# A change to a kernel

A Trainium2 kernel in raw Bass. Each change is traced through the code before it is run; then its result is given, and at the end why.

## The inputs

From the reference program:

~~~python
kernel_name = 'mk_gnn_resnorm_d4_gnn_r32_6e6a53'
~~~

The reference program's inputs, by name, type and shape:

~~~text
x: float32 [3125, 16]
src: int32 [103125]
dst: int32 [103125]
edge_attr_16: float32 [103125, 16]
edge_attr_8: float32 [103125, 8]
edge_type_230: int32 [103125]
edge_type_8: int32 [103125]
node_vec1: float32 [3125, 1]
L1_gnn_W1: float32 [8, 16, 32]
L1_gnn_root1: float32 [16, 32]
L1_gnn_b1: float32 [32]
L1_gnn_W2: float32 [8, 32, 16]
L1_gnn_root2: float32 [32, 16]
L1_gnn_b2: float32 [16]
L2_gnn_rel_weight: float32 [230, 16, 16]
L2_gnn_loop_weight: float32 [16, 16]
L2_gnn_rel_emb: float32 [230, 16]
L3_gnn_W_msg_tp: float32 [16, 8, 16]
L3_gnn_W_msg_lin: float32 [16, 16]
L3_gnn_W_upd_tp: float32 [16, 16, 16]
L3_gnn_W_upd_lin: float32 [16, 16]
~~~

## The kernel

This version passes the check below. Parts that the changes do not touch are left out, as marked.

~~~python
from contextlib import ExitStack
import concourse.bass as bass
from concourse import mybir
F32 = mybir.dt.float32
BF16 = mybir.dt.bfloat16
I32 = mybir.dt.int32
ALU = mybir.AluOpType
ACT = mybir.ActivationFunctionType
AX_X = mybir.AxisListType.X
RMAX = bass.bass_isa.ReduceOp.max
P = 128
N_NODES = 3125
N_EDGES = 103125
NW = -(-N_NODES // P)
T = -(-N_EDGES // P)
G = 13
NG = T // G
assert T % G == 0 and NG % 2 == 0
RUN = 3
RUNS = -(-G // RUN)
D = 16
R1 = 8
H1 = 32
R2 = 230
A8 = 8
BANK = 512
WIDE = NW * R1 * D
BN = P // R1
NB = P * NW // BN
BW = P // BN
F = D + 1
BANK_B = BANK // F - 1
BANKS_B = -(-NB // BANK_B)
SUMS_B = BANKS_B * BANK_B
SHIFT = P - BN
MOVE = SUMS_B * F
TAB = R2 * D
CH = (TAB + D) // 8
LAST_TAB = TAB - 7 * CH
K1 = D + 1
KX = 3 * K1
KS = 2 * KX
C = 0.01
EPS = 1e-6
MIN_NORM = 1e-10
BALL_EPS = 1e-5
LN_EPS = 1e-5
MAXN = (1.0 - BALL_EPS) / 0.1
SMALL_ATANH = 0.2
SUB = [(0, 7), (7, G)]
def build(nc, x, dst, src, tile_first, attr16, attr8, rel230, rel8, w1, root1, b1, w2, root2, b2,
          relw, loopw, relemb, wmsg, wmlin, wupd, wulin, out):
    x_table = nc.dram_tensor("x_table", [P * NW, D], F32, kind="Internal").ap()
    y_table = nc.dram_tensor("y_table", [P * NW * R1, D], F32, kind="Internal").ap()
    t_table = nc.dram_tensor("t_table", [P * NW * R2, D], F32, kind="Internal").ap()
    z_table = nc.dram_tensor("z_table", [P * NW, D], F32, kind="Internal").ap()
    ctx = ExitStack()
    with ctx:
        def sb(name, shape, dt=F32):
            return ctx.enter_context(nc.sbuf_tensor(name, shape, dt))
        def sem(name):
            return ctx.enter_context(nc.semaphore(name))
# ... lines 63 to 65 left out
        dst_blk = sb("dst_blk", [P, T])
        src_lane = sb("src_lane", [P, T])
        src_win = sb("src_win", [P, T])
        src_row = sb("src_row", [P, T])
        dst_row = sb("dst_row", [P, T])
        gather_row = sb("gather_row", [P, T], I32)
        first_off = sb("first_off", [P, NG, RUNS], I32)
        big = sb("big", [P, T * D])
        weights_big = sb("weights_big", [P, TAB + D])
        moving = sb("moving", [P, 2, MOVE])
        hot_lane = sb("hot_lane", [P, 2, G, P])
        rows = sb("rows", [P, 2, G, D])
        row_index = sb("row_index", [P, 2, G], I32)
        hot_small = sb("hot_small", [P, G * NW])
        hot_wide = sb("hot_wide", [P, NB])
        sq_e = sb("sq_e", [P, G, D])
        msg = sb("msg", [P, 2, G, D + 1])
        col = {n: sb("e_" + n, [P, G]) for n in ("ss", "ssc", "z", "t", "rz", "u", "a", "q", "f")}
        count = sb("count", [P, 2 * P])
        select = sb("select", [P, R1 + 1, P + SHIFT])
        lane = sb("lane", [P, P])
        part = sb("part", [P, 1])
# ... lines 88 to 104 left out
        xc = sb("xc", [P, NW, D])
        na = sb("na", [P, NW, D])
        nb = sb("nb", [P, NW, D])
# ... lines 108 to 117 left out
        acc = ctx.enter_context(nc.psum_tensor("acc", [P, 7 * BANK], F32))
        misc = ctx.enter_context(nc.psum_tensor("misc", [P, BANK], F32))
# ... lines 120 to 133 left out
        attr8_sb = big[:, 0:T * A8].rearrange("p (t d) -> p t d", d=A8)
        outer_e = [big[:, T * A8 + s * G * P:T * A8 + (s + 1) * G * P] for s in range(2)]
        outer_T = [weights_big[:, s * G * P:(s + 1) * G * P].rearrange("p (k e) -> p k e", e=P) for s in range(2)]
        int_a = moving[:, 0, 0:T].bitcast(I32)
        int_b = moving[:, 0, T:2 * T].bitcast(I32)
        int_c = moving[:, 0, 2 * T:3 * T].bitcast(I32)
        int_d = moving[:, 0, 3 * T:4 * T].bitcast(I32)
        int_e = moving[:, 1, 0:T].bitcast(I32)
        int_t = moving[:, 1, T:2 * T].bitcast(I32)
        flt_w = moving[:, 1, 2 * T:3 * T]
        flt_t = moving[:, 1, 3 * T:4 * T]
# ... lines 145 to 167 left out
        s_landed = {ph: [sem(f"rows_landed_{ph}_{s}") for s in range(2)] for ph in ("l1a", "l1b", "l2", "l3")}
        PH = ("l0", "l1a", "l1b", "l2", "l3")
# ... lines 170 to 183 left out
        s_outer = sem("outer_ready")
# ... lines 185 to 187 left out
        s_silu = sem("message_silu_ready")
        s_out = sem("output_ready")
        s_done = sem("output_stored")
        block = ctx.enter_context(nc.Block())
        def pairs(eng, body, peel=2):
            for g in range(peel):
                body(g, g % 2, g // 2)
            with eng.Fori(peel // 2, NG // 2) as i:
                body(2 * i, 0, i)
                body(2 * i + 1, 1, i)
        def windows(eng, body):
            body(0, 0, 0)
            body(1, 1, 0)
            with eng.Fori(1, NW // 2) as i:
                body(2 * i, 0, i)
                body(2 * i + 1, 1, i)
            body(NW - 1, 0, NW // 2)
        def later(g):
            return not isinstance(g, int) or g >= 2
        def not_first(g):
            return not isinstance(g, int) or g >= 1
        def at(g):
            return bass.ds(g * G, G)
        COLUMNS = {"l0": F, "l1a": D, "l1b": D, "l2": F}
        means_b = moving[:, 1, 0:NB * D].rearrange("p (b d) -> p b d", d=D)
# ... lines 213 to 219 left out
        def _(sp):
            for to, frm in ((int_a, dst), (int_b, src), (int_c, rel8), (int_d, rel230),
                            (int_e, tile_first.partition_broadcast(P))):
                sp.dma_start(to, frm).then_inc(s_edges, 16)
            sp.dma_start(xin[:, :, :].rearrange("p w d -> p (w d)"), x).then_inc(s_edges, 16)
            sp.dma_start(big[:, :], attr16).then_inc(s_attr16, 16)
            sp.wait_ge(s_consts, 1)
            for to, frm in ((w1_sb[:, :], w1), (root1_sb[0:D, :], root1), (root1_sb[D:D + 1, :], b1),
                            (w2_sb[0:H1, 0:R1 * D], w2), (w2_sb[0:H1, R1 * D:], root2),
                            (w2_sb[H1:H1 + 1, R1 * D:], b2),
# ... lines 230 to 232 left out
                            (wupd_sb[:, 0, :], wupd[0:P, :]), (wupd_sb[:, 1, :], wupd[P:2 * P, :]),
                            (wulin_sb[:, :], wulin)):
                sp.dma_start(to, frm).then_inc(s_weights, 16)
            sp.wait_ge(s_table, 1)
            sp.dma_start(x_table.rearrange("(p w) d -> p (w d)", p=P),
                         xc[:, :, :].rearrange("p w d -> p (w d)")).then_inc(s_written, 16)
            sp.wait_ge(s_wsplit, 3)
            for q in range(6):
                sp.dma_start(w_high_mid[q * K1:(q + 1) * K1, :], w_part[q // 3]).then_inc(s_wstack, 16)
            for q in range(3):
                sp.dma_start(w_low[q * K1:(q + 1) * K1, :], w_part[2]).then_inc(s_wstack, 16)
            sp.wait_ge(s_table, 2)
            sp.dma_start(y_table.rearrange("(p w) d -> p (w d)", p=P), moving[:, 0, 0:WIDE]).then_inc(s_written, 16)
            t_rows = t_table.rearrange("(p w r) d -> p w (r d)", p=P, w=NW)
            def store(w, s, i):
                sp.wait_ge(s_ev_a, 4 * (w + 1))
                sp.wait_ge(s_ev_v, 4 * (w + 1))
                sp.dma_start(t_rows[:, bass.ds(w, 1), :], stage[s][:, None, :]).then_inc(s_tabst[s], 16)
            windows(sp, store)
            sp.wait_ge(s_tabst[0], 16 * (NW // 2 + 1))
            sp.wait_ge(s_tabst[1], 16 * (NW // 2))
            sp.dma_start(big[:, 0:T * A8], attr8).then_inc(s_attr8, 16)
            sp.wait_ge(s_table, 3)
            sp.dma_start(z_table.rearrange("(p w) d -> p (w d)", p=P),
                         xc[:, :, :].rearrange("p w d -> p (w d)")).then_inc(s_written, 16)
            sp.wait_ge(s_out, 1)
            sp.dma_start(out, xc[:, :, :].rearrange("p w d -> p (w d)")).then_inc(s_done, 16)
            sp.wait_ge(s_done, 16)
        @block.gpsimd
        def _(pool):
# ... lines 263 to 265 left out
            nc.gpsimd.iota(part[:, :], [[0, 1]], base=0, channel_multiplier=1,
                           allow_small_or_imprecise_dtypes=True).then_inc(s_iota, 1)
            pool.wait_ge(s_violation, 1)
            nc.gpsimd.partition_all_reduce(flag[:, 1:2], flag[:, 0:1], P, RMAX).then_inc(s_allviol, 1)
            def gather(n, ph, table):
                def group(g, s, i):
                    if later(g):
                        pool.wait_ge(s_ready[ph] if ph != "l3" else s_outer, g - 1)
                        pool.wait_ge(s_landed[ph][s], 16 * G * i)
                    nc.gpsimd.tensor_copy(row_index[:, s, :], gather_row[:, at(g)]).then_inc(s_staged, 1)
                    pool.wait_ge(s_staged, n * NG + g + 1)
                    pool.sem_inc(s_seen, 1)
                    for k in range(G):
                        nc.gpsimd.indirect_dma_start(
                            out=rows[:, s, k, :], out_offset=None, in_=table,
                            in_offset=bass.IndirectOffsetOnAxis(ap=row_index[:, s, k:k + 1], axis=0),
                        ).then_inc(s_landed[ph][s], 16)
                pairs(pool, group)
                pool.wait_ge(s_landed[ph][0], 16 * G * NG // 2)
                pool.wait_ge(s_landed[ph][1], 16 * G * NG // 2)
            pool.wait_ge(s_index, 1)
            pool.wait_ge(s_written, 16)
            gather(0, "l1a", x_table)
            pool.wait_ge(s_index, 2)
            pool.wait_ge(s_written, 32)
            gather(1, "l1b", y_table)
# ... lines 292 to 334 left out
            def last_layer(g, s, i):
                if later(g):
                    act.wait_ge(s_mps, g - 1)
                act.wait_ge(s_trans, g + 1)
                for c in range(0, G, 4):
                    n = min(4, G - c)
                    last = nc.scalar.copy(outer_T[s][:, c:c + n, :].rearrange("p k e -> p (k e)"),
                                          zt_ps[:, c * P:(c + n) * P])
                last.then_inc(s_outT, 1)
                act.wait_ge(s_mps, g + 1)
                if later(g):
                    act.wait_ge(s_ready["l3"], 2 * (g - 1))
                nc.scalar.activation(msg[:, s, :, 0:D], m_ps[s].rearrange("p (k d) -> p k d", d=D), ACT.Silu,
                                     scale=float((D * A8) ** -0.5)).then_inc(s_silu, 1)
# ... lines 349 to 353 left out
        def _(dve):
            V = nc.vector
            steps = [0]
            asked = [0]
            def link(ins):
                steps[0] += 1
                ins.then_inc(s_dve, 1)
                dve.wait_ge(s_dve, steps[0])
# ... lines 362 to 384 left out
            def bits(to, ids, op, n):
                link(V.tensor_scalar(int_t, ids, n, None, op))
                link(V.tensor_copy(to, int_t))
            SHR = ALU.arith_shift_right
            bits(dst_key[:, :], int_a, ALU.bitwise_and, BN - 1)
            bits(dst_blk[:, :], int_a, SHR, BN.bit_length() - 1)
            bits(flt_w, int_e, SHR, BN.bit_length() - 1)
            bits(src_row[:, :], int_a, ALU.bitwise_and, P - 1)
            bits(flt_t, int_a, SHR, P.bit_length() - 1)
            link(V.scalar_tensor_tensor(dst_row[:, :], src_row[:, :], float(NW), flt_t, ALU.mult, ALU.add))
            bits(src_lane[:, :], int_b, ALU.bitwise_and, P - 1)
            bits(src_win[:, :], int_b, SHR, P.bit_length() - 1)
            link(V.tensor_copy(rel_f[:, :], int_c))
            link(V.tensor_copy(rel230_f[:, :], int_d))
            link(V.scalar_tensor_tensor(src_row[:, :], src_lane[:, :], float(NW), src_win[:, :], ALU.mult, ALU.add))
            V.tensor_copy(gather_row[:, :], src_row[:, :]).then_inc(s_index, 1)
            link(V.scalar_tensor_tensor(dst_key[:, :], dst_key[:, :], float(R1), rel_f[:, :], ALU.mult, ALU.add))
            link(V.tensor_tensor(flt_t, dst_blk[:, :], flt_w, ALU.subtract))
            link(V.scalar_tensor_tensor(flt_u, flt_t, -1.0, flt_t, ALU.add, ALU.mult))
            V.reduce_max(flag[:, 0:1], flt_u, AX_X).then_inc(s_violation, 1)
            dve.wait_ge(s_allviol, 1)
            link(V.tensor_scalar(flag[:, 2:3], flag[:, 1:2], 0.0, None, ALU.is_equal))
# ... lines 407 to 427 left out
            def hot_of(to, n, keys):
                return V.tensor_tensor(to, count[:, None, 0:n].to_broadcast([P, G, n]),
                                       keys[:, :, None].to_broadcast([P, G, n]), ALU.is_equal)
            NORM_STEPS = 11
            def norms(s, g, base):
                v = rows[:, s, :, :]
                n = [0]
                def step(ins):
                    n[0] += 1
                    ins.then_inc(s_step["l2"], 1)
                    dve.wait_ge(s_step["l2"], base + n[0])
                step(V.tensor_tensor(sq_e[:, :, :], v, v, ALU.mult))
                step(V.reduce_sum(col["ss"][:, :], sq_e[:, :, :], AX_X))
                V.tensor_scalar(col["ssc"][:, :], col["ss"][:, :], MIN_NORM, None, ALU.max).then_inc(s_norm, 1)
                dve.wait_ge(s_tanh, 2 * g + 2)
                step(V.reciprocal(col["rz"][:, :], col["z"][:, :]))
                step(V.tensor_tensor(col["u"][:, :], col["t"][:, :], col["rz"][:, :], ALU.mult))
                step(V.tensor_tensor(col["a"][:, :], col["u"][:, :], col["u"][:, :], ALU.mult))
                step(V.tensor_tensor(col["a"][:, :], col["a"][:, :], col["ss"][:, :], ALU.mult))
                step(V.tensor_scalar(col["q"][:, :], col["a"][:, :], -C, 1.0 + EPS, ALU.mult, ALU.add))
                step(V.reciprocal(col["q"][:, :], col["q"][:, :]))
                step(V.tensor_scalar(msg[:, s, :, D], col["q"][:, :], 2.0, None, ALU.mult))
                step(V.tensor_tensor(col["f"][:, :], msg[:, s, :, D], col["u"][:, :], ALU.mult))
                step(V.tensor_tensor(msg[:, s, :, 0:D], v, bc(col["f"], D), ALU.mult))
                assert n[0] == NORM_STEPS
            def near_messages(ph):
                before = NORM_STEPS if ph == "l2" else 0
                def group(g, s, i):
                    if not_first(g):
                        dve.wait_ge(s_ready[ph], g)
                    if later(g):
                        dve.wait_ge(s_used[ph], g - 1)
                    if ph == "l0":
                        val = attr16_sb[:, at(g), :]
                    else:
                        dve.wait_ge(s_landed[ph][s], 16 * G * (i + 1))
                        val = rows[:, s, :, :]
                    if ph == "l2":
                        norms(s, g, (before + 1) * g)
                        val = msg[:, s, :, :]
                    mv = near(s)
                    f = val.shape[2]
                    blocks = hot_small[:, 0:G * 2].rearrange("p (k b) -> p k b", k=G)
                    hot_of(blocks, 2, dst_blk[:, at(g)]).then_inc(s_step[ph], 1)
                    dve.wait_ge(s_step[ph], (before + 1) * (g + 1))
                    V.tensor_tensor(mv[:, :, :, 0:f], blocks[:, :, :, None].to_broadcast([P, G, 2, f]),
                                    val[:, :, None, :].to_broadcast([P, G, 2, f]), ALU.mult)
                    if ph == "l0":
                        V.tensor_copy(mv[:, :, :, D], blocks)
                    hot_of(hot_lane[:, s, :, :], P, dst_key[:, at(g)]).then_inc(s_ready[ph], 1)
                pairs(dve, group)
            def wide_messages(ph):
                before = NORM_STEPS if ph == "l2" else 0
                hot = hot_wide[:, :]
                def group(g, s, i):
                    if not_first(g):
                        dve.wait_ge(s_ready[ph], g)
                    if later(g):
                        dve.wait_ge(s_wused[ph], G * (g - 1))
                    if ph != "l0":
                        dve.wait_ge(s_landed[ph][s], 16 * G * (i + 1))
                    if ph == "l2":
                        norms(s, g, (before + G) * g)
                    hot_of(hot_lane[:, s, :, :], P, dst_key[:, at(g)])
                    for k in range(G):
                        tile = G * g + k
                        one = bass.ds(tile, 1)
                        val = {"l0": attr16_sb[:, one, :], "l2": msg[:, s, k:k + 1, :]}.get(ph, rows[:, s, k:k + 1, :])
                        f = val.shape[2]
                        if k:
                            dve.wait_ge(s_wready[ph], tile)
                        if not isinstance(g, int) or tile >= 2:
                            dve.wait_ge(s_wused[ph], tile - 1)
                        mv = wide((s * G + k) % 2)
                        V.tensor_tensor(hot, count[:, 0:NB], dst_blk[:, one].to_broadcast([P, NB]),
                                        ALU.is_equal).then_inc(s_step[ph], 1)
                        dve.wait_ge(s_step[ph], (before + G) * g + before + k + 1)
                        if ph == "l0":
                            V.tensor_copy(mv[:, :, D], hot)
                        V.tensor_tensor(mv[:, :, 0:f], hot[:, :, None].to_broadcast([P, NB, f]),
                                        val.to_broadcast([P, NB, f]), ALU.mult).then_inc(s_wready[ph], 1)
                    dve.wait_ge(s_wready[ph], G * (g + 1))
                    V.memset(tick[:, :], 0.0).then_inc(s_ready[ph], 1)
                pairs(dve, group)
            def messages(ph):
                with dve.If(narrow):
                    near_messages(ph)
                with dve.Else():
                    wide_messages(ph)
            def to_tensor(ins):
                posed[0] += 1
                ins.then_inc(s_topose, 1)
                dve.wait_ge(s_posed, posed[0])
            posed = [0]
            def flat(ap):
                return ap.rearrange("p w d -> p (w d)")
# ... lines 524 to 526 left out
                firsts = sums_b.rearrange("p (k b) f -> p k b f", k=BANKS_B)[:, 1:, 0, :]
                return V.tensor_tensor(firsts, firsts, acc_bank[:, 0:BANKS_B - 1, BANK_B * F:(BANK_B + 1) * F], ALU.add)
            dve.wait_ge(s_attr16, 16)
            messages("l0")
            to_tensor(sums_out(1))
            link(V.tensor_scalar(inv_key[:, :], sums_b[:, 0:NB, D], 1.0, None, ALU.max))
            link(V.reciprocal(inv_key[:, :], inv_key[:, :]))
# ... lines 534 to 542 left out
            link(V.tensor_tensor(w_node[:, :], s_["g"][:, :], s_["f"][:, :], ALU.mult))
            layer_norm(nb[:, :, :])
            V.tensor_copy(x_one[:, :, 0:D], xc[:, :, :]).then_inc(s_table, 1)
            dve.wait_ge(s_weights, 14 * 16)
            for i in range(3):
                V.tensor_copy(w_part[i], w_rows).then_inc(s_wsplit, 1)
                if i < 2:
                    dve.wait_ge(s_wsplit, i + 1)
                    link(V.tensor_tensor(w_rows, w_rows, w_part[i], ALU.subtract))
            messages("l1a")
            V.scalar_tensor_tensor(gather_row[:, :], src_row[:, :], float(R1), rel_f[:, :], ALU.mult, ALU.add
                                   ).then_inc(s_index, 1)
            link(sums_out(2))
# ... lines 556 to 658 left out
            V.memset(tick[:, :], 0.0).then_inc(s_table, 1)
            dve.wait_ge(s_table, 3)
            V.memset(tick[:, :], 0.0).then_inc(s_sumread, 1)
            dve.wait_ge(s_attr8, 16)
            hot_src = hot_small[:, :].rearrange("p (k w) -> p k w", k=G)
            def outer(g, s, i):
                dve.wait_ge(s_landed["l3"][s], 16 * G * (i + 1))
                if later(g):
                    dve.wait_ge(s_trans, g - 1)
                V.tensor_tensor(outer_e[s].rearrange("p (k i j) -> p k i j", i=D, j=A8),
                                rows[:, s, :, :][:, :, :, None].to_broadcast([P, G, D, A8]),
                                attr8_sb[:, at(g), :][:, :, None, :].to_broadcast([P, G, D, A8]), ALU.mult
                                ).then_inc(s_outer, 1)
            def by_src(g, s):
                if not_first(g):
                    dve.wait_ge(s_ready["l3"], 2 * g)
                if later(g):
                    dve.wait_ge(s_used["l3"], 2 * g - 2)
                hot_of(hot_src, NW, src_win[:, at(g)])
                hot_of(hot_lane[:, s, :, :], P, src_lane[:, at(g)]).then_inc(s_step["l3"], 1)
                dve.wait_ge(s_step["l3"], g + 1)
                dve.wait_ge(s_silu, g + 1)
                for q, (k0, k1) in enumerate(SUB):
                    if not_first(g):
                        dve.wait_ge(s_used["l3"], 2 * g - 1 + q)
                    n = k1 - k0
                    V.tensor_tensor(moving[:, q, 0:n * NW * D].rearrange("p (k w d) -> p k w d", w=NW, d=D),
                                    hot_src[:, k0:k1, :][:, :, :, None].to_broadcast([P, n, NW, D]),
                                    msg[:, s, k0:k1, 0:D][:, :, None, :].to_broadcast([P, n, NW, D]), ALU.mult
                                    ).then_inc(s_ready["l3"], 1)
            def last_layer(g, s, i):
                outer(g, s, i)
                if later(g):
                    by_src(g - 2, s)
            pairs(dve, last_layer, peel=4)
            by_src(NG - 2, 0)
            by_src(NG - 1, 1)
            dve.wait_ge(s_summed, 5)
# ... lines 697 to 714 left out
        def _(pe):
            M = nc.tensor
# ... lines 717 to 724 left out
            def add(to, lanes, mv):
                return M.matmul(to, lanes, mv, start=False, stop=False, skip_group_check=True)
            def close():
                M.matmul(acc[:, 0:P], zeros[:, 0:P], zeros[:, 0:P], start=False, stop=True,
                         skip_group_check=True).then_inc(s_summed, 1)
            def scatter(ph):
                f = COLUMNS[ph]
                def near_group(g, s, i):
                    loads[0] += 1
                    first = [pe.alloc_register(f"first_column_{loads[0]}_{k}") for k in range(RUNS)]
                    pe.load(first, first_off[0:1, bass.ds(g, 1), :])
                    cols = [pe.snap(r, donate=True, min_val=0, max_val=7 * BANK - 2 * F) for r in first]
                    pe.wait_ge(s_ready[ph], g + 1)
                    for k in range(G):
                        to = acc[:, bass.ds(cols[k // RUN], 2 * F)].rearrange("p (b f) -> p b f", f=F)
                        last = add(to[:, :, 0:f], hot_lane[:, s, k, :], near(s)[:, k, :, 0:f])
                    last.then_inc(s_used[ph], 1)
                def wide_group(g, s, i):
                    for k in range(G):
                        pe.wait_ge(s_wready[ph], G * g + k + 1)
                        mv = wide((s * G + k) % 2)
                        for b in range(BANKS_B):
                            n = min(BANK_B, NB - b * BANK_B)
                            to = acc_bank[:, b, 0:n * F].rearrange("p (b f) -> p b f", f=F)
                            last = add(to[:, :, 0:f], hot_lane[:, s, k, :], mv[:, b * BANK_B:b * BANK_B + n, 0:f])
                        last.then_inc(s_wused[ph], 1)
                clear(BANKS_B)
                with pe.If(narrow):
                    pairs(pe, near_group)
                with pe.Else():
                    pairs(pe, wide_group)
                close()
# ... lines 757 to 761 left out
            def operand_ready():
                turn[0] += 1
                pe.wait_ge(s_topose, turn[0])
# ... lines 765 to 768 left out
            scatter("l0")
            operand_ready()
            to_nodes(misc[:, 0:NW * F], sums_b, R1).then_inc(s_posed, 1)
            scatter("l1a")
            pe.wait_ge(s_weights, 14 * 16)
            operand_ready()
            for r in range(R1):
# ... lines 776 to 831 left out
                    last = M.matmul(m_ps[s][:, k * D:(k + 1) * D], outer_T[s][:, k, :], wmsg_sb[:, :],
                                    start=True, stop=True)
                last.then_inc(s_mps, 1)
            def add_by_src(g, s):
                for q, (k0, k1) in enumerate(SUB):
                    pe.wait_ge(s_ready["l3"], 2 * g + q + 1)
                    for k in range(k0, k1):
                        last = add(acc_src, hot_lane[:, s, k, :],
                                   moving[:, q, (k - k0) * NW * D:(k - k0 + 1) * NW * D])
                    last.then_inc(s_used["l3"], 1)
            def last_layer(g, s, i):
                transpose_outer(g, s)
                if later(g):
                    add_by_src(g - 2, s)
                message(g, s)
            pairs(pe, last_layer, peel=4)
            add_by_src(NG - 2, 0)
            add_by_src(NG - 1, 1)
            close()
# ... lines 851 to 874 left out
def kernel(x, src, dst, edge_attr_16, edge_attr_8, edge_type_230, edge_type_8, node_vec1, L1_gnn_W1, L1_gnn_root1,
# ... lines 876 to 880 left out
    def edges(a, fill):
        a = np.asarray(a)
        pad = np.full((P * T - N_EDGES,) + a.shape[1:], fill, a.dtype)
        a = np.concatenate([a, pad]).reshape(T, P, -1)
        return np.ascontiguousarray(a.transpose(1, 0, 2).reshape(P, -1))
    def nodes(a):
        a = np.asarray(a)
        a = np.concatenate([a, np.zeros((P * NW - N_NODES, a.shape[1]), a.dtype)]).reshape(NW, P, -1)
        return np.ascontiguousarray(a.transpose(1, 0, 2).reshape(P, -1))
    past = (N_NODES - 1) | (BN - 1)
    assert past >= N_NODES
    dst_e = edges(dst, past)
    run_first = np.repeat(dst_e[0].reshape(NG, G)[:, ::RUN], RUN, axis=1)[:, :G].reshape(1, T)
    relw = np.asarray(L2_gnn_rel_weight)
    arrays = {
        "x": nodes(x), "dst": dst_e, "src": edges(src, past), "tile_first": run_first,
        "attr16": edges(edge_attr_16, 0), "attr8": edges(edge_attr_8, 0),
        "rel230": edges(edge_type_230, 0), "rel8": edges(edge_type_8, 0),
        "w1": np.asarray(L1_gnn_W1).reshape(R1 * D, H1), "root1": np.asarray(L1_gnn_root1),
# ... lines 900 to 908 left out
    args = {k: nc.dram_tensor("in_" + k, a.shape, mybir.dt.from_np(a.dtype), kind="ExternalInput").ap()
            for k, a in arrays.items()}
    out = nc.dram_tensor("out", [P, NW * D], F32, kind="ExternalOutput").ap()
    build(nc, out=out, **args)
# ... lines 913 to 916 left out
~~~

## The check

Each version is built for the chip and then run in the instruction-level simulator with its race detector on. The run must end, and the outputs must be finite and agree with the reference within bounds. A version can fail by a data race, a semaphore race, a deadlock, NaN or inf, wrong values, a read of memory that it has not written, or a refusal by the build. The simulator fills memory that was never written with NaN and refuses most reads of bytes that still belong to an earlier tile.

## Change 1, to the kernel above

~~~diff
--- before.py
+++ after.py
@@ -16,6 +16,8 @@
 G = 13
 NG = T // G
 assert T % G == 0 and NG % 2 == 0
+ON_CHIP = {"l1a": 5, "l3": 2}
+MAX_ON = max(ON_CHIP.values())
 RUN = 3
 RUNS = -(-G // RUN)
 D = 16
@@ -48,12 +50,13 @@
 MAXN = (1.0 - BALL_EPS) / 0.1
 SMALL_ATANH = 0.2
 SUB = [(0, 7), (7, G)]
-def build(nc, x, dst, src, tile_first, attr16, attr8, rel230, rel8, w1, root1, b1, w2, root2, b2,
+def build(nc, x, dst, src, dst_flat, src_flat, tile_first, attr16, attr8, rel230, rel8, w1, root1, b1, w2, root2, b2,
           relw, loopw, relemb, wmsg, wmlin, wupd, wulin, out):
     x_table = nc.dram_tensor("x_table", [P * NW, D], F32, kind="Internal").ap()
     y_table = nc.dram_tensor("y_table", [P * NW * R1, D], F32, kind="Internal").ap()
     t_table = nc.dram_tensor("t_table", [P * NW * R2, D], F32, kind="Internal").ap()
     z_table = nc.dram_tensor("z_table", [P * NW, D], F32, kind="Internal").ap()
+    lane_rows = {ph: nc.dram_tensor(f"lane_rows_{ph}", [P, T], BF16, kind="Internal").ap() for ph in ON_CHIP}
     ctx = ExitStack()
     with ctx:
         def sb(name, shape, dt=F32):
@@ -66,6 +69,7 @@
         dst_blk = sb("dst_blk", [P, T])
         src_lane = sb("src_lane", [P, T])
         src_win = sb("src_win", [P, T])
+        dst_win = sb("dst_win", [P, T])
         src_row = sb("src_row", [P, T])
         dst_row = sb("dst_row", [P, T])
         gather_row = sb("gather_row", [P, T], I32)
@@ -78,6 +82,7 @@
         row_index = sb("row_index", [P, 2, G], I32)
         hot_small = sb("hot_small", [P, G * NW])
         hot_wide = sb("hot_wide", [P, NB])
+        hot_window = sb("hot_window", [P, MAX_ON, NW])
         sq_e = sb("sq_e", [P, G, D])
         msg = sb("msg", [P, 2, G, D + 1])
         col = {n: sb("e_" + n, [P, G]) for n in ("ss", "ssc", "z", "t", "rz", "u", "a", "q", "f")}
@@ -134,6 +139,19 @@
         attr8_sb = big[:, 0:T * A8].rearrange("p (t d) -> p t d", d=A8)
         outer_e = [big[:, T * A8 + s * G * P:T * A8 + (s + 1) * G * P] for s in range(2)]
         outer_T = [weights_big[:, s * G * P:(s + 1) * G * P].rearrange("p (k e) -> p k e", e=P) for s in range(2)]
+        own = 2 * G * P + T * A8
+        hot_T = [big[:, own + s * MAX_ON * P // 2:own + (s + 1) * MAX_ON * P // 2].bitcast(BF16) for s in range(2)]
+        own += MAX_ON * P
+        lane_row = [big[:, own + s * MAX_ON * P // 2:own + (s + 1) * MAX_ON * P // 2].bitcast(BF16) for s in range(2)]
+        own += MAX_ON * P
+        all_windows = [big[:, own + s * NW * D:own + (s + 1) * NW * D] for s in range(2)]
+        own += 2 * NW * D
+        x_part = [big[:, own + i * NW * D // 2:own + (i + 1) * NW * D // 2].bitcast(BF16) for i in range(3)]
+        own += 3 * NW * D // 2
+        assert own <= T * D
+        hot_flat = hot_lane[:, :, :, :].rearrange("p s k e -> p (s k e)")
+        flat_i = [hot_flat[:, i * T:(i + 1) * T].bitcast(I32) for i in range(2)]
+        flat_b = [hot_flat[:, (4 + i) * T // 2:(5 + i) * T // 2].bitcast(BF16) for i in range(2)]
         int_a = moving[:, 0, 0:T].bitcast(I32)
         int_b = moving[:, 0, T:2 * T].bitcast(I32)
         int_c = moving[:, 0, 2 * T:3 * T].bitcast(I32)
@@ -188,13 +206,25 @@
         s_silu = sem("message_silu_ready")
         s_out = sem("output_ready")
         s_done = sem("output_stored")
+        s_flat = sem("flat_indices_loaded")
+        s_lanes = sem("lane_rows_ready")
+        s_lstored = sem("lane_rows_stored")
+        s_xpart = sem("feature_parts_ready")
+        s_lrow = {ph: [sem(f"lane_row_loaded_{ph}_{s}") for s in range(2)] for ph in ON_CHIP}
+        s_hotT = {ph: sem(f"hot_T_ready_{ph}") for ph in ON_CHIP}
+        s_allw = {ph: sem(f"all_windows_ready_{ph}") for ph in ON_CHIP}
+        s_kept = {ph: sem(f"own_window_kept_{ph}") for ph in ON_CHIP}
+        s_hotw = {ph: sem(f"hot_window_ready_{ph}") for ph in ON_CHIP}
+        s_row = {ph: sem(f"row_on_chip_ready_{ph}") for ph in ON_CHIP}
         block = ctx.enter_context(nc.Block())
-        def pairs(eng, body, peel=2):
+        def pairs(eng, body, peel=2, tail=0):
             for g in range(peel):
                 body(g, g % 2, g // 2)
-            with eng.Fori(peel // 2, NG // 2) as i:
+            with eng.Fori(peel // 2, (NG - tail) // 2) as i:
                 body(2 * i, 0, i)
                 body(2 * i + 1, 1, i)
+            for g in range(NG - tail, NG):
+                body(g, g % 2, g // 2)
         def windows(eng, body):
             body(0, 0, 0)
             body(1, 1, 0)
@@ -206,6 +236,8 @@
             return not isinstance(g, int) or g >= 2
         def not_first(g):
             return not isinstance(g, int) or g >= 1
+        def has_next(g, n=1):
+            return not isinstance(g, int) or g + n < NG
         def at(g):
             return bass.ds(g * G, G)
         COLUMNS = {"l0": F, "l1a": D, "l1b": D, "l2": F}
@@ -223,6 +255,8 @@
                 sp.dma_start(to, frm).then_inc(s_edges, 16)
             sp.dma_start(xin[:, :, :].rearrange("p w d -> p (w d)"), x).then_inc(s_edges, 16)
             sp.dma_start(big[:, :], attr16).then_inc(s_attr16, 16)
+            for i, frm in enumerate((src_flat, dst_flat)):
+                sp.dma_start(flat_i[i], frm).then_inc(s_flat, 16)
             sp.wait_ge(s_consts, 1)
             for to, frm in ((w1_sb[:, :], w1), (root1_sb[0:D, :], root1), (root1_sb[D:D + 1, :], b1),
                             (w2_sb[0:H1, 0:R1 * D], w2), (w2_sb[0:H1, R1 * D:], root2),
@@ -233,6 +267,9 @@
                             (wupd_sb[:, 0, :], wupd[0:P, :]), (wupd_sb[:, 1, :], wupd[P:2 * P, :]),
                             (wulin_sb[:, :], wulin)):
                 sp.dma_start(to, frm).then_inc(s_weights, 16)
+            sp.wait_ge(s_lanes, 1)
+            for i, ph in enumerate(("l1a", "l3")):
+                sp.dma_start(lane_rows[ph], flat_b[i]).then_inc(s_lstored, 16)
             sp.wait_ge(s_table, 1)
             sp.dma_start(x_table.rearrange("(p w) d -> p (w d)", p=P),
                          xc[:, :, :].rearrange("p w d -> p (w d)")).then_inc(s_written, 16)
@@ -241,6 +278,17 @@
                 sp.dma_start(w_high_mid[q * K1:(q + 1) * K1, :], w_part[q // 3]).then_inc(s_wstack, 16)
             for q in range(3):
                 sp.dma_start(w_low[q * K1:(q + 1) * K1, :], w_part[2]).then_inc(s_wstack, 16)
+            sp.wait_ge(s_lstored, 32)
+            def load_lanes(ph):
+                n = ON_CHIP[ph]
+                flat = lane_rows[ph].rearrange("(o p) t -> o (p t)", o=1).rearrange("o (g e) -> o g e", g=NG)
+                def load(g, s, i):
+                    if later(g):
+                        sp.wait_ge(s_hotT[ph], g - 1)
+                    frm = flat[:, bass.ds(g, 1), (G - n) * P:].rearrange("o g e -> o (g e)")
+                    sp.dma_start(lane_row[s][:, 0:n * P], frm.partition_broadcast(P)).then_inc(s_lrow[ph][s], 16)
+                pairs(sp, load)
+            load_lanes("l1a")
             sp.wait_ge(s_table, 2)
             sp.dma_start(y_table.rearrange("(p w) d -> p (w d)", p=P), moving[:, 0, 0:WIDE]).then_inc(s_written, 16)
             t_rows = t_table.rearrange("(p w r) d -> p w (r d)", p=P, w=NW)
@@ -255,6 +303,7 @@
             sp.wait_ge(s_table, 3)
             sp.dma_start(z_table.rearrange("(p w) d -> p (w d)", p=P),
                          xc[:, :, :].rearrange("p w d -> p (w d)")).then_inc(s_written, 16)
+            load_lanes("l3")
             sp.wait_ge(s_out, 1)
             sp.dma_start(out, xc[:, :, :].rearrange("p w d -> p (w d)")).then_inc(s_done, 16)
             sp.wait_ge(s_done, 16)
@@ -268,21 +317,22 @@
             pool.wait_ge(s_violation, 1)
             nc.gpsimd.partition_all_reduce(flag[:, 1:2], flag[:, 0:1], P, RMAX).then_inc(s_allviol, 1)
             def gather(n, ph, table):
+                tiles = G - ON_CHIP.get(ph, 0)
                 def group(g, s, i):
                     if later(g):
                         pool.wait_ge(s_ready[ph] if ph != "l3" else s_outer, g - 1)
-                        pool.wait_ge(s_landed[ph][s], 16 * G * i)
+                        pool.wait_ge(s_landed[ph][s], 16 * tiles * i)
                     nc.gpsimd.tensor_copy(row_index[:, s, :], gather_row[:, at(g)]).then_inc(s_staged, 1)
                     pool.wait_ge(s_staged, n * NG + g + 1)
                     pool.sem_inc(s_seen, 1)
-                    for k in range(G):
+                    for k in range(tiles):
                         nc.gpsimd.indirect_dma_start(
                             out=rows[:, s, k, :], out_offset=None, in_=table,
                             in_offset=bass.IndirectOffsetOnAxis(ap=row_index[:, s, k:k + 1], axis=0),
                         ).then_inc(s_landed[ph][s], 16)
                 pairs(pool, group)
-                pool.wait_ge(s_landed[ph][0], 16 * G * NG // 2)
-                pool.wait_ge(s_landed[ph][1], 16 * G * NG // 2)
+                pool.wait_ge(s_landed[ph][0], 16 * tiles * NG // 2)
+                pool.wait_ge(s_landed[ph][1], 16 * tiles * NG // 2)
             pool.wait_ge(s_index, 1)
             pool.wait_ge(s_written, 16)
             gather(0, "l1a", x_table)
@@ -390,8 +440,8 @@
             bits(dst_blk[:, :], int_a, SHR, BN.bit_length() - 1)
             bits(flt_w, int_e, SHR, BN.bit_length() - 1)
             bits(src_row[:, :], int_a, ALU.bitwise_and, P - 1)
-            bits(flt_t, int_a, SHR, P.bit_length() - 1)
-            link(V.scalar_tensor_tensor(dst_row[:, :], src_row[:, :], float(NW), flt_t, ALU.mult, ALU.add))
+            bits(dst_win[:, :], int_a, SHR, P.bit_length() - 1)
+            link(V.scalar_tensor_tensor(dst_row[:, :], src_row[:, :], float(NW), dst_win[:, :], ALU.mult, ALU.add))
             bits(src_lane[:, :], int_b, ALU.bitwise_and, P - 1)
             bits(src_win[:, :], int_b, SHR, P.bit_length() - 1)
             link(V.tensor_copy(rel_f[:, :], int_c))
@@ -399,6 +449,14 @@
             link(V.scalar_tensor_tensor(src_row[:, :], src_lane[:, :], float(NW), src_win[:, :], ALU.mult, ALU.add))
             V.tensor_copy(gather_row[:, :], src_row[:, :]).then_inc(s_index, 1)
             link(V.scalar_tensor_tensor(dst_key[:, :], dst_key[:, :], float(R1), rel_f[:, :], ALU.mult, ALU.add))
+            dve.wait_ge(s_flat, 32)
+            for i in range(2):
+                link(V.tensor_scalar(int_t, flat_i[i], P - 1, None, ALU.bitwise_and))
+                last = V.tensor_copy(flat_b[i], int_t)
+                if i == 0:
+                    link(last)
+            last.then_inc(s_lanes, 1)
+            dve.wait_ge(s_lanes, 1)
             link(V.tensor_tensor(flt_t, dst_blk[:, :], flt_w, ALU.subtract))
             link(V.scalar_tensor_tensor(flt_u, flt_t, -1.0, flt_t, ALU.add, ALU.mult))
             V.reduce_max(flag[:, 0:1], flt_u, AX_X).then_inc(s_violation, 1)
@@ -450,17 +508,58 @@
                 step(V.tensor_tensor(col["f"][:, :], msg[:, s, :, D], col["u"][:, :], ALU.mult))
                 step(V.tensor_tensor(msg[:, s, :, 0:D], v, bc(col["f"], D), ALU.mult))
                 assert n[0] == NORM_STEPS
+            def lanes_hot(ph, g, s, i):
+                n = ON_CHIP[ph]
+                win = {"l1a": src_win, "l3": dst_win}[ph]
+                dve.wait_ge(s_lrow[ph][s], 16 * (i + 1))
+                if later(g):
+                    dve.wait_ge(s_allw[ph], n * (g - 1))
+                V.tensor_scalar(hot_T[s][:, 0:n * P], lane_row[s][:, 0:n * P], part[:, 0:1], None, ALU.is_equal
+                                ).then_inc(s_hotT[ph], 1)
+                if not_first(g):
+                    dve.wait_ge(s_kept[ph], n * g)
+                V.tensor_tensor(hot_window[:, 0:n, :], count[:, None, 0:NW].to_broadcast([P, n, NW]),
+                                win[:, bass.ds(g * G + G - n, n)][:, :, None].to_broadcast([P, n, NW]), ALU.is_equal
+                                ).then_inc(s_hotw[ph], 1)
+            def keep(ph, g, s, k):
+                n = ON_CHIP[ph]
+                if k == 0:
+                    dve.wait_ge(s_hotw[ph], g + 1)
+                dve.wait_ge(s_allw[ph], n * g + k + 1)
+                if not isinstance(g, int) or n * g + k >= 2:
+                    dve.wait_ge(s_row[ph], n * g + k - 1)
+                V.tensor_tensor(all_windows[(n * s + k) % 2].rearrange("p (w d) -> p w d", d=D),
+                                misc[:, 0:NW * D].rearrange("p (w d) -> p w d", d=D),
+                                hot_window[:, k, :][:, :, None].to_broadcast([P, NW, D]), ALU.mult
+                                ).then_inc(s_kept[ph], 1)
+            def own_row(ph, g, s, k):
+                n = ON_CHIP[ph]
+                dve.wait_ge(s_kept[ph], n * g + k + 1)
+                V.reduce_sum(rows[:, s, G - n + k, :], all_windows[(n * s + k) % 2].rearrange("p (w d) -> p d w", d=D),
+                             AX_X).then_inc(s_row[ph], 1)
+            def own_rows(ph, g, s):
+                n = ON_CHIP[ph]
+                for k in range(n):
+                    keep(ph, g, s, k)
+                    if k:
+                        own_row(ph, g, s, k - 1)
+                own_row(ph, g, s, n - 1)
             def near_messages(ph):
                 before = NORM_STEPS if ph == "l2" else 0
+                on = ON_CHIP.get(ph, 0)
                 def group(g, s, i):
                     if not_first(g):
                         dve.wait_ge(s_ready[ph], g)
+                    if on and has_next(g):
+                        keep(ph, g + 1, 1 - s, 0)
                     if later(g):
                         dve.wait_ge(s_used[ph], g - 1)
                     if ph == "l0":
                         val = attr16_sb[:, at(g), :]
                     else:
-                        dve.wait_ge(s_landed[ph][s], 16 * G * (i + 1))
+                        dve.wait_ge(s_landed[ph][s], 16 * (G - on) * (i + 1))
+                        if on:
+                            dve.wait_ge(s_row[ph], on * (g + 1))
                         val = rows[:, s, :, :]
                     if ph == "l2":
                         norms(s, g, (before + 1) * g)
@@ -475,17 +574,34 @@
                     if ph == "l0":
                         V.tensor_copy(mv[:, :, :, D], blocks)
                     hot_of(hot_lane[:, s, :, :], P, dst_key[:, at(g)]).then_inc(s_ready[ph], 1)
-                pairs(dve, group)
+                    if on and has_next(g):
+                        for k in range(1, on):
+                            keep(ph, g + 1, 1 - s, k)
+                            own_row(ph, g + 1, 1 - s, k - 1)
+                        own_row(ph, g + 1, 1 - s, on - 1)
+                        if has_next(g, 2):
+                            lanes_hot(ph, g + 2, s, i + 1)
+                if on:
+                    lanes_hot(ph, 0, 0, 0)
+                    own_rows(ph, 0, 0)
+                    lanes_hot(ph, 1, 1, 0)
+                pairs(dve, group, tail=2 if on else 0)
             def wide_messages(ph):
                 before = NORM_STEPS if ph == "l2" else 0
                 hot = hot_wide[:, :]
+                on = ON_CHIP.get(ph, 0)
                 def group(g, s, i):
                     if not_first(g):
                         dve.wait_ge(s_ready[ph], g)
                     if later(g):
                         dve.wait_ge(s_wused[ph], G * (g - 1))
+                    if on:
+                        own_rows(ph, g, s)
+                        if has_next(g):
+                            lanes_hot(ph, g + 1, 1 - s, i + s)
+                        dve.wait_ge(s_row[ph], on * (g + 1))
                     if ph != "l0":
-                        dve.wait_ge(s_landed[ph][s], 16 * G * (i + 1))
+                        dve.wait_ge(s_landed[ph][s], 16 * (G - on) * (i + 1))
                     if ph == "l2":
                         norms(s, g, (before + G) * g)
                     hot_of(hot_lane[:, s, :, :], P, dst_key[:, at(g)])
@@ -508,12 +624,22 @@
                                         val.to_broadcast([P, NB, f]), ALU.mult).then_inc(s_wready[ph], 1)
                     dve.wait_ge(s_wready[ph], G * (g + 1))
                     V.memset(tick[:, :], 0.0).then_inc(s_ready[ph], 1)
-                pairs(dve, group)
+                if on:
+                    lanes_hot(ph, 0, 0, 0)
+                pairs(dve, group, tail=2 if on else 0)
             def messages(ph):
                 with dve.If(narrow):
                     near_messages(ph)
                 with dve.Else():
                     wide_messages(ph)
+            def split_features():
+                link(V.tensor_copy(nb[:, :, :], xc[:, :, :]))
+                for i in range(3):
+                    ins = V.tensor_copy(x_part[i], flat(nb[:, :, :]))
+                    if i < 2:
+                        link(ins)
+                        link(V.tensor_tensor(flat(nb[:, :, :]), flat(nb[:, :, :]), x_part[i], ALU.subtract))
+                ins.then_inc(s_xpart, 1)
             def to_tensor(ins):
                 posed[0] += 1
                 ins.then_inc(s_topose, 1)
@@ -543,12 +669,14 @@
             link(V.tensor_tensor(w_node[:, :], s_["g"][:, :], s_["f"][:, :], ALU.mult))
             layer_norm(nb[:, :, :])
             V.tensor_copy(x_one[:, :, 0:D], xc[:, :, :]).then_inc(s_table, 1)
+            split_features()
             dve.wait_ge(s_weights, 14 * 16)
             for i in range(3):
                 V.tensor_copy(w_part[i], w_rows).then_inc(s_wsplit, 1)
                 if i < 2:
                     dve.wait_ge(s_wsplit, i + 1)
                     link(V.tensor_tensor(w_rows, w_rows, w_part[i], ALU.subtract))
+            dve.wait_ge(s_lstored, 32)
             messages("l1a")
             V.scalar_tensor_tensor(gather_row[:, :], src_row[:, :], float(R1), rel_f[:, :], ALU.mult, ALU.add
                                    ).then_inc(s_index, 1)
@@ -659,17 +787,19 @@
             V.memset(tick[:, :], 0.0).then_inc(s_table, 1)
             dve.wait_ge(s_table, 3)
             V.memset(tick[:, :], 0.0).then_inc(s_sumread, 1)
+            split_features()
             dve.wait_ge(s_attr8, 16)
             hot_src = hot_small[:, :].rearrange("p (k w) -> p k w", k=G)
             def outer(g, s, i):
-                dve.wait_ge(s_landed["l3"][s], 16 * G * (i + 1))
+                dve.wait_ge(s_landed["l3"][s], 16 * (G - ON_CHIP["l3"]) * (i + 1))
+                dve.wait_ge(s_row["l3"], ON_CHIP["l3"] * (g + 1))
                 if later(g):
                     dve.wait_ge(s_trans, g - 1)
                 V.tensor_tensor(outer_e[s].rearrange("p (k i j) -> p k i j", i=D, j=A8),
                                 rows[:, s, :, :][:, :, :, None].to_broadcast([P, G, D, A8]),
                                 attr8_sb[:, at(g), :][:, :, None, :].to_broadcast([P, G, D, A8]), ALU.mult
                                 ).then_inc(s_outer, 1)
-            def by_src(g, s):
+            def by_src(g, s, rows_of=None):
                 if not_first(g):
                     dve.wait_ge(s_ready["l3"], 2 * g)
                 if later(g):
@@ -679,6 +809,10 @@
                 dve.wait_ge(s_step["l3"], g + 1)
                 dve.wait_ge(s_silu, g + 1)
                 for q, (k0, k1) in enumerate(SUB):
+                    if rows_of is not None:
+                        keep("l3", rows_of, 1 - s, q)
+                        if q:
+                            own_row("l3", rows_of, 1 - s, q - 1)
                     if not_first(g):
                         dve.wait_ge(s_used["l3"], 2 * g - 1 + q)
                     n = k1 - k0
@@ -686,11 +820,22 @@
                                     hot_src[:, k0:k1, :][:, :, :, None].to_broadcast([P, n, NW, D]),
                                     msg[:, s, k0:k1, 0:D][:, :, None, :].to_broadcast([P, n, NW, D]), ALU.mult
                                     ).then_inc(s_ready["l3"], 1)
+                if rows_of is not None:
+                    own_row("l3", rows_of, 1 - s, 1)
             def last_layer(g, s, i):
                 outer(g, s, i)
+                dve.wait_ge(s_outer, g + 1)
                 if later(g):
-                    by_src(g - 2, s)
-            pairs(dve, last_layer, peel=4)
+                    by_src(g - 2, s, rows_of=g + 1 if has_next(g) else None)
+                else:
+                    own_rows("l3", g + 1, 1 - s)
+                if has_next(g, 2):
+                    lanes_hot("l3", g + 2, s, i + 1)
+            assert ON_CHIP["l3"] == len(SUB)
+            lanes_hot("l3", 0, 0, 0)
+            own_rows("l3", 0, 0)
+            lanes_hot("l3", 1, 1, 0)
+            pairs(dve, last_layer, peel=4, tail=2)
             by_src(NG - 2, 0)
             by_src(NG - 1, 1)
             dve.wait_ge(s_summed, 5)
@@ -727,9 +872,20 @@
             def close():
                 M.matmul(acc[:, 0:P], zeros[:, 0:P], zeros[:, 0:P], start=False, stop=True,
                          skip_group_check=True).then_inc(s_summed, 1)
+            def on_chip(ph, g, s, k):
+                n = ON_CHIP[ph]
+                if k == 0:
+                    pe.wait_ge(s_hotT[ph], g + 1)
+                if not isinstance(g, int) or n * g + k >= 1:
+                    pe.wait_ge(s_kept[ph], n * g + k)
+                for i in range(3):
+                    last = M.matmul(misc[:, 0:NW * D], hot_T[s][:, k * P:(k + 1) * P], x_part[i],
+                                    start=(i == 0), stop=(i == 2))
+                last.then_inc(s_allw[ph], 1)
             def scatter(ph):
                 f = COLUMNS[ph]
-                def near_group(g, s, i):
+                on = ON_CHIP.get(ph, 0)
+                def near_group(g, s, rows_of=None):
                     loads[0] += 1
                     first = [pe.alloc_register(f"first_column_{loads[0]}_{k}") for k in range(RUNS)]
                     pe.load(first, first_off[0:1, bass.ds(g, 1), :])
@@ -738,8 +894,24 @@
                     for k in range(G):
                         to = acc[:, bass.ds(cols[k // RUN], 2 * F)].rearrange("p (b f) -> p b f", f=F)
                         last = add(to[:, :, 0:f], hot_lane[:, s, k, :], near(s)[:, k, :, 0:f])
+                        if rows_of is not None and k % 3 == 2 and k // 3 + 1 < on:
+                            on_chip(ph, rows_of, s, k // 3 + 1)
                     last.then_inc(s_used[ph], 1)
+                def near_step(g, s, i):
+                    if not on:
+                        near_group(g, s)
+                    elif isinstance(g, int) and g == 0:
+                        for k in range(on):
+                            on_chip(ph, 1, 1, k)
+                    elif has_next(g):
+                        on_chip(ph, g + 1, 1 - s, 0)
+                        near_group(g - 1, 1 - s, rows_of=g + 1)
+                    else:
+                        near_group(g - 1, 1 - s)
+                        near_group(g, s)
                 def wide_group(g, s, i):
+                    for k in range(on):
+                        on_chip(ph, g, s, k)
                     for k in range(G):
                         pe.wait_ge(s_wready[ph], G * g + k + 1)
                         mv = wide((s * G + k) % 2)
@@ -750,7 +922,9 @@
                         last.then_inc(s_wused[ph], 1)
                 clear(BANKS_B)
                 with pe.If(narrow):
-                    pairs(pe, near_group)
+                    for k in range(on):
+                        on_chip(ph, 0, 0, k)
+                    pairs(pe, near_step, tail=2 if on else 0)
                 with pe.Else():
                     pairs(pe, wide_group)
                 close()
@@ -769,6 +943,7 @@
             scatter("l0")
             operand_ready()
             to_nodes(misc[:, 0:NW * F], sums_b, R1).then_inc(s_posed, 1)
+            pe.wait_ge(s_xpart, 1)
             scatter("l1a")
             pe.wait_ge(s_weights, 14 * 16)
             operand_ready()
@@ -832,8 +1007,10 @@
                     last = M.matmul(m_ps[s][:, k * D:(k + 1) * D], outer_T[s][:, k, :], wmsg_sb[:, :],
                                     start=True, stop=True)
                 last.then_inc(s_mps, 1)
-            def add_by_src(g, s):
+            def add_by_src(g, s, rows_of=None):
                 for q, (k0, k1) in enumerate(SUB):
+                    if rows_of is not None:
+                        on_chip("l3", rows_of, 1 - s, q)
                     pe.wait_ge(s_ready["l3"], 2 * g + q + 1)
                     for k in range(k0, k1):
                         last = add(acc_src, hot_lane[:, s, k, :],
@@ -842,9 +1019,15 @@
             def last_layer(g, s, i):
                 transpose_outer(g, s)
                 if later(g):
-                    add_by_src(g - 2, s)
+                    add_by_src(g - 2, s, rows_of=g + 1 if has_next(g) else None)
+                else:
+                    for k in range(ON_CHIP["l3"]):
+                        on_chip("l3", g + 1, 1 - s, k)
                 message(g, s)
-            pairs(pe, last_layer, peel=4)
+            pe.wait_ge(s_xpart, 2)
+            for k in range(ON_CHIP["l3"]):
+                on_chip("l3", 0, 0, k)
+            pairs(pe, last_layer, peel=4, tail=2)
             add_by_src(NG - 2, 0)
             add_by_src(NG - 1, 1)
             close()
@@ -891,9 +1074,12 @@
     assert past >= N_NODES
     dst_e = edges(dst, past)
     run_first = np.repeat(dst_e[0].reshape(NG, G)[:, ::RUN], RUN, axis=1)[:, :G].reshape(1, T)
+    def flat(a):
+        a = np.asarray(a)
+        return np.concatenate([a, np.full(P * T - N_EDGES, past, a.dtype)]).reshape(P, T)
     relw = np.asarray(L2_gnn_rel_weight)
     arrays = {
-        "x": nodes(x), "dst": dst_e, "src": edges(src, past), "tile_first": run_first,
+        "x": nodes(x), "dst_flat": flat(dst), "src_flat": flat(src), "dst": dst_e, "src": edges(src, past), "tile_first": run_first,
         "attr16": edges(edge_attr_16, 0), "attr8": edges(edge_attr_8, 0),
         "rel230": edges(edge_type_230, 0), "rel8": edges(edge_type_8, 0),
         "w1": np.asarray(L1_gnn_W1).reshape(R1 * D, H1), "root1": np.asarray(L1_gnn_root1),
~~~

### Trace

1. Hunks in order.
   - Constants: `ON_CHIP = {"l1a": 5, "l3": 2}`, `MAX_ON` = 5.
   - DRAM `lane_rows`, inputs `dst_flat` and `src_flat`, SBUF `dst_win` and `hot_window`.
   - Views inside `big`: `hot_T`, `lane_row`, `all_windows`, `x_part`. Views inside `hot_lane`: `flat_i`, `flat_b`.
   - Semaphores `s_flat`, `s_lanes`, `s_lstored`, `s_xpart`, `s_lrow`, `s_hotT`, `s_allw`, `s_kept`, `s_hotw`, `s_row`. `pairs` gains `tail`.
   - SP: flat index loads, lane row stores, `load_lanes` twice.
   - Pool: gathers only `tiles` = 8 (l1a), 13 (l1b, l2), 11 (l3) per group.
   - DVE: `dst_win`, flat lane ids, `lanes_hot`/`keep`/`own_row`, `split_features`, changed group order, a wait on `s_lstored` before l1a.
   - PE: `on_chip` into `misc`, shifted `near_step`, additions to l3.
   - Host: `flat`.

2. Sizes. T = 806, NG = 62, NW = 25. `big` has 12896 columns. The views begin at 2·13·128 + 6448 = 9776; `hot_T` ends at 10416, `lane_row` at 11056, `all_windows` at 11856, `x_part` at 12456. The assert holds. `hot_flat` has 3328 columns: `flat_i` covers 0–806 and 806–1612, `flat_b` covers 1612–2015 and 2015–2418. Everything fits.

3. `big` holds attr16 until l0 ends. Can the new views overwrite it early? `split_features()` stands after l0 in DVE order, and SP's `load_lanes("l1a")` stands after `sp.wait_ge(s_table, 1)`, which DVE raises after `messages("l0")`. With the linked DVE steps between l0 and `split_features()`, whose waits cover l0's reads, that closes it. The location of `stage` is left out.

4. Flat indices on DVE. `dve.wait_ge(s_flat, 32)` covers both loads. Trip 0 writes `int_t` (linked), then `flat_b[0]` (linked); trip 1 reuses `int_t` only after that link. `last.then_inc(s_lanes, 1)` signals SP. Lane ids are at most 127, exact in bf16. On the host, `flat` keeps edge order, so edge t·128 + p sits at flat position t·128 + p, and `(G - n) * P` selects the last n tiles of each group. Values are consistent.

5. The lane row store. SP runs `sp.wait_ge(s_lanes, 1)` and then `sp.dma_start(lane_rows[ph], flat_b[i]).then_inc(s_lstored, 16)`. Those DMAs read `hot_lane` columns 1612–2418. Who next writes those bytes? `messages("l0")` does. In both branches group 0 writes `hot_of(hot_lane[:, s, :, :], P, ...)` with s = 0, columns 0–1664, overlapping `flat_b[0]` in 1612–1664. Group 1, s = 1, writes columns 1664–3328, covering the rest of `flat_b[0]` and all of `flat_b[1]`.

6. Does a wait put those DMAs before the writes? `s_lstored` is a new semaphore, so only the diff can wait on it. The two waits are SP's, after `s_table` 1, and DVE's `dve.wait_ge(s_lstored, 32)`, directly before `messages("l1a")`. Both come after l0. DVE's own `dve.wait_ge(s_lanes, 1)` shows only that `flat_b` was written, not read.

7. Could another path order it indirectly? Before l0, DVE waits on `s_allviol` (Pool) and `s_attr16`. The attr16 DMA was issued before the lane row stores. In l0, `s_used` and `s_wused` come from PE. Any chain must contain a wait that sees the stores complete, and before l0 only `s_lstored` reports that. SP's next instructions after the stores begin with `sp.wait_ge(s_table, 1)`, so nothing later on SP can release l0 either. The Trainium skill's DMA page states that the completion semaphore is the ordering an author has, reached at its full increment. The DMA read and the DVE write are therefore unordered. In practice the all-reduce and layer code may give the DMA time, but time is not an order.

8. l1a narrow flow. DVE raises hotT 1, then does `own_rows(0)`, fed by PE's five `on_chip(ph, 0, 0, k)`, then hotT 2. DVE group 0 does `keep(1, .., 0)` needing `s_allw` 6; PE step 0 runs `on_chip(1, 1, k)`, with kept 5 present. At k = 1 PE needs kept 6, which that keep gives. Group 1 keeps row 10 (allw 11), and PE step 1 puts `on_chip(2, 0)` before `near_group(0)`. Inside it, k = 2, 5, 8, 11 issue rows 1–4 of group 2, needing kept 11–14, supplied by group 1's keep and its tail loop. Group 2 waits `s_used` 1, raised at the end of step 1. The Fori covers g = 2–59; tails 60 and 61 end with `near_group(60)` and `near_group(61)`. No cycle appears.

9. Buffer reuse there. `lanes_hot(g)` rewrites `hot_T[s]` after allw n·(g−1), that is, after groups up to g−2. `hot_window` is rewritten after kept n·g. `all_windows` alternates, guarded by `s_row` two back. `lane_row[s]` reloads after hotT g−1. Each guard matches its reader.

10. `misc`. PE waits `s_xpart` 1 before l1a, which follows DVE's use of the l0 result. Each `on_chip` opens with `start=True` and waits for the previous keep, so the bank is not written under a DVE read on the printed lines. Where `m_ps` and `zt_ps` lie is left out, so whether l3 shares that bank stays open. The bf16 operands and the 400-column fp32 output are legal.

11. l3. `by_src(g-2, s, rows_of=g+1)` matches PE's `add_by_src(g - 2, s, rows_of=g + 1)`, two rows per group, interleaved with `SUB` in the same order. `dve.wait_ge(s_outer, g + 1)` guards the row reuse. Pool's thresholds use 16·11. Nothing stalls.

12. Weighing. The on-chip pipeline traces cleanly. The fault met first lies in l0: the store of `flat_b` reads `hot_lane` while l0's one-hot writes overwrite it, with the only completion wait placed one layer too late. The missing order exists on every schedule, so the race detector is expected to report it. The main doubt is whether a store that finishes early in time is still reported.

Verdict before the run: it fails with a data race (chance of passing: 9 in 100).

### Result

The version failed with a data race.

~~~text
RaceCondition: Single-core race (core 0)
WRITE(hot_lane) without proper synchronization with prior op READ(hot_lane) that updates lane_rows_stored to 16, but this WRITE only waited on lane_rows_stored >= 0. The prior op is SDMA packets on HWDGE queue of SP (qSPDynamicHW) engines 0,1,2,3,4,5,6,7,8,9,10,11,12,13,14,15 (#23 on engine 0).
Prior Instruction I-77 :  SP DMACopy wait:S[lane_rows_ready]>=1 out=[dt.bfloat16@lane_rows_l1a_set:[[806, 128], [1, 806]]] in=[dt.bfloat16@hot_lane_set+3224:[[6656, 128], [1, 806]]] queue=qSPDynamicHW mode=Copy oob_is_err=True cce_op=AluOpType.bypass single_packet=False ant_dge_precooked=True  update:S[lane_rows_stored]+=16
Current Instruction I-1312 : DVE TensorTensor out=[dt.float32@hot_lane_set:[[3328, 128], [1, 1664]]] in=[dt.float32@count_set:[[256, 128], [0, 13], [1, 128]], dt.float32@dst_key_set:[[806, 128], [1, 13], [0, 128]]] op=AluOpType.is_equal  update:S[messages_ready_l0]++1
~~~

## Trying a fix

Steps 5 to 7 found this fault. I-77 is the first SP store, reading bf16 offset 3224, fp32 column 1612; I-1312 is the l0 one-hot write of columns 0–1664, which waited on `lane_rows_stored` >= 0. The full count of both stores, 32, has to precede `messages("l0")`.

~~~diff
--- before.py
+++ after.py
@@ -654,4 +654,5 @@
                 return V.tensor_tensor(firsts, firsts, acc_bank[:, 0:BANKS_B - 1, BANK_B * F:(BANK_B + 1) * F], ALU.add)
             dve.wait_ge(s_attr16, 16)
+            dve.wait_ge(s_lstored, 32)
             messages("l0")
             to_tensor(sums_out(1))
@@ -677,5 +678,4 @@
                     dve.wait_ge(s_wsplit, i + 1)
                     link(V.tensor_tensor(w_rows, w_rows, w_part[i], ALU.subtract))
-            dve.wait_ge(s_lstored, 32)
             messages("l1a")
             V.scalar_tensor_tensor(gather_row[:, :], src_row[:, :], float(R1), rel_f[:, :], ALU.mult, ALU.add
~~~

The moved wait stands before both branches of l0 and counts 16 + 16, so it orders both stores before every one-hot write. SP issues them after `s_consts` and `s_lanes`, both of which should come before l0, so no cycle appears. The old place needs no second wait, because DVE has already passed it. The remaining risk is a second fault in the new l1a or l3 pipeline, or a PSUM overlap of `misc` in left-out lines. Chance of passing: 80 in 100.

The patched version passed the check.

The run confirms that the moved wait removes the reported race and that no further fault stops the simulator; the patched version was not run on a chip. The patch cures the fault. It gives up only the overlap of the two stores with l0's first writes, and keeps the whole on-chip gather. The forecast's placing of `s_consts` before l0 rests on left-out lines.

## Why change 1 failed

The rule is the one from the Trainium skill's DMA page that step 7 uses: only the full completion count shows that a transfer is over. `s_lanes` says that the ids are written, not that they have been read. Before the change, no DMA on the printed lines read `hot_lane`, so the same l0 writes needed no such wait. A chip can be harmed: a late DMA would store one-hot data as lane ids in `lane_rows`. Whether the real timing opens that window was not tried.

The trace in hindsight. Steps 5 to 7 decided it: step 5 found the overlap, step 6 the misplaced wait, and step 7 found no indirect order. One step is false in its words: step 12 says "the only completion wait placed one layer too late"; there are two waits on `s_lstored`, DVE's and SP's, as step 6 itself counted, and both follow l0. Step 12's doubt is settled so far that the detector reported the missing wait; whether the DMA had finished in time is not shown. The patched version supports steps 8 to 11 in the simulator. Step 3 left the place of `stage`, and step 10 that of `m_ps` and `zt_ps`, to omitted lines.

To carry over. When a DMA's source is placed in a view of a buffer that a later phase rewrites, compare the byte ranges and check that a wait for the DMA's full completion count is ordered, directly or through other engines, before the first write over those bytes.
